# Two adapter layers, ternary convolutional feed-forward and a routed mixture of experts

A Trainium2 kernel in raw Bass, and a series of changes to it. Each change is traced through the code, then its result is given.

The main loop `ITER` runs `NB + 3` steps as a software pipeline: in step `i` the first adapter handles batch `i`, the up-projection and convolution batch `i - 1`, the ternary output batch `i - 2`, and the second adapter with the router batch `i - 3`. The tensor engine does matmuls and transposes into PSUM, the scalar and vector engines move and combine the results, and the Pool engine does small arithmetic and scatters token rows into `sent` by expert. The vector engine then builds a tile list, and a ring of `RING = 8` buffers carries 128-row tiles: the sync engine loads `xr[u]`, the engines compute one expert, and the Pool engine scatters `yr[u]` into `done`. Last, `done` is read back by token for the output. Buffers are reused singly, in twos or in rings, and explicit semaphores order the reuse across engines.

## The inputs

The reference program's inputs, by name, type and shape:

~~~text
x: float32 [8, 256, 256]
itok_B_0_8: int32 [8]
itok_B_0_6: int32 [8]
L0_cond_W1: float32 [10, 256, 64]
L0_cond_b1: float32 [10, 64]
L0_cond_W2: float32 [10, 64, 256]
L0_cond_b2: float32 [10, 256]
L0_cond_gamma: float32 [10, 256]
L0_cond_beta: float32 [10, 256]
L0_ffn_w1: float32 [1024, 256]
L0_ffn_conv_w: float32 [1024, 1, 3]
L0_ffn_conv_b: float32 [1024]
L0_ffn_w2: float32 [256, 1024]
L1_cond_down_w: float32 [8, 256, 128]
L1_cond_down_b: float32 [8, 128]
L1_cond_up_w: float32 [8, 128, 256]
L1_cond_up_b: float32 [8, 256]
L1_cond_ln_g: float32 [8, 256]
L1_cond_ln_b: float32 [8, 256]
L1_ffn_router_weight: float32 [16, 256]
L1_ffn_router_bias: float32 [16]
L1_ffn_w_gate: float32 [16, 128, 256]
L1_ffn_w_up: float32 [16, 128, 256]
L1_ffn_w_down: float32 [16, 256, 128]
~~~

## The kernel

This version passes the check below. Parts that the changes do not touch are left out, as marked.

~~~python
from contextlib import ExitStack
import concourse.bass as bass
from concourse import mybir
ALU = mybir.AluOpType
ACT = mybir.ActivationFunctionType
AX_X = mybir.AxisListType.X
F32 = mybir.dt.float32
BF16 = mybir.dt.bfloat16
I32 = mybir.dt.int32
U32 = mybir.dt.uint32
P = 128
MAGIC = 1.5 * 2.0 ** 23
LN_EPS = 1e-5
QUANT_MIN = 1e-5
QMAX = 127.0
INV_E = 0.36787944117144233
GROUPS, GROUPS_KEPT, TOP_K = 4, 2, 4
NEG_INF = -1e9
ROUTED_SCALE = 2.5
def build(nc, x, xT, id0, id1, l0_w1, l0_b1, l0_w2b2, l0_gamma, l0_beta, w1T, conv, w2T,
          l1_down, l1_down_b, l1_up, l1_up_b, l1_gamma, l1_beta, routerT, router_bias,
          gate_upT, downT, out, sent, done):
    NB, S, D = x.shape
    TOK = NB * S
    NT = TOK // P
    TB = S // P
    DK = D // P
    A0 = l0_w1.shape[2]
    A1 = l1_down.shape[2]
    F = w1T.shape[1]
    FC = F // P
    NP = FC // 2
    E = routerT.shape[1]
    HI = downT.shape[0]
    ROW = sent.shape[1]
    REGION = TOK + P
    HT = NT // 2
    HB = NB // 2
    assert A1 == P and HI == P and TB == 2 and DK == 2
    LIVE = (TOP_K * TOK + E * (P - 1)) // P
    RING = 8
    TILES = (LIVE + RING - 1) // RING * RING
    with ExitStack() as ctx:
        def sb(name, shape, dt=F32):
            return ctx.enter_context(nc.sbuf_tensor(name, shape, dt))
        def ps(name, cols):
            return ctx.enter_context(nc.psum_tensor(name, [P, cols], F32))
        def sem(name):
            return ctx.enter_context(nc.semaphore(name))
# ... lines 50 to 135 left out
        dest = sb("dest", [P, NT, TOP_K], I32)
        slot_id = sb("slot_id", [P, NT, TOP_K], I32)
        rows = sb("rows", [P, HT, TOP_K, ROW])
        pad = sb("pad", [P, ROW])
        cnt = sb("cnt", [1, 4, E])
        cnt_i = sb("cnt_i", [1, E], I32)
        zrow = sb("zrow", [1, E])
        tj = sb("tj", [1, TILES])
        t_mask, t_prod = (sbuf_s[n][0:1, :, :].rearrange("a c t -> a (c t)")[:, 0:TILES * E].rearrange(
            "a (t e) -> a t e", e=E) for n in range(2))
        t_f = sb("t_f", [1, 3, TILES])
        t_exp = sb("t_exp", [1, TILES], I32)
        t_row = sb("t_row", [1, TILES], I32)
        xr = [sbuf_s[n // 4][:, 2 * (n % 4):2 * (n % 4) + 2, :].rearrange("p a b -> p (a b)")[:, 0:ROW] for n in range(RING)]
        yr = [zb[:, n // 4, (n % 4) * D:(n % 4 + 1) * D] for n in range(RING)]
        xTe = [x1T[:, :, n * P:(n + 1) * P] for n in range(2)]
        sg = [yk[:, n, 0:HI] for n in range(2)]
        he = [ya[:, n, 0:HI] for n in range(2)]
        hTe = [za[:, n, 0:HI] for n in range(2)]
        slots = [rows[:, 2 * n:2 * n + 1, :, 0:D] for n in range(4)]
        s_const = sem("s_const"); s_ident = sem("s_ident"); s_iota = sem("s_iota")
        s_w1 = sem("s_w1"); s_w2 = sem("s_w2"); s_small = sem("s_small"); s_ew = sem("s_ew")
        s_x = [sem(f"s_in{n}") for n in range(2)]
        s_p0 = [sem(f"s_p0_{n}") for n in range(2)]
        s_p1 = [sem(f"s_p1_{n}") for n in range(2)]
        s_dve = sem("s_dve")
        s_wsum = sem("s_wsum"); s_wtot = sem("s_wtot"); s_tern = sem("s_tern")
        s_hT = sem("s_hT"); s_hr = sem("s_hr"); s_ya = sem("s_ya"); s_mva = sem("s_mva")
        s_rsa = sem("s_rsa"); s_q1 = sem("s_q1"); s_za = sem("s_za"); s_rb = sem("s_rb")
        s_zaT = sem("s_zaT"); s_qT = sem("s_qT"); s_rbT = sem("s_rbT"); s_deq = sem("s_deq")
        s_h = sem("s_h"); s_g = sem("s_g"); s_c0 = sem("s_c0"); s_tap = sem("s_tap"); s_silu = sem("s_silu")
        s_sT = sem("s_sT"); s_q2 = sem("s_q2"); s_zb = sem("s_zb"); s_zbT = sem("s_zbT")
        s_q2d = sem("s_q2d"); s_q2a = sem("s_q2a"); s_y2 = sem("s_y2"); s_x1 = sem("s_x1")
        s_x1b = sem("s_x1b"); s_x1T = sem("s_x1T"); s_x1Te = sem("s_x1Te"); s_zk = sem("s_zk")
        s_zr = sem("s_zr"); s_yk = sem("s_yk"); s_mvc = sem("s_mvc"); s_rsc = sem("s_rsc")
        s_xf = sem("s_xf"); s_xfT = sem("s_xfT"); s_xfTe = sem("s_xfTe"); s_rows = sem("s_rows")
        s_lgp = sem("s_lgp"); s_lg = sem("s_lg"); s_pool = sem("s_pool")
        s_ex = sem("s_ex"); s_mask = sem("s_mask"); s_pre = sem("s_pre"); s_dest = sem("s_dest")
        s_cnt = sem("s_cnt"); s_table = sem("s_table"); s_padr = sem("s_padr")
        s_sent = [sem(f"s_sent{n}") for n in range(HT)]
        s_pad = sem("s_pad")
        s_xr = [sem(f"s_xr{n}") for n in range(RING)]
        s_back = [sem(f"s_back{n}") for n in range(RING)]
        e_xT = sem("e_xT"); e_xTc = sem("e_xTc"); e_gu = sem("e_gu"); e_sg = sem("e_sg")
        e_h = sem("e_h"); e_hT = sem("e_hT"); e_hTc = sem("e_hTc"); e_y = sem("e_y"); e_yc = sem("e_yc"); e_turn = sem("e_turn")
        s_slots = [sem(f"s_slots{n}") for n in range(4)]
        s_sum = sem("s_sum"); s_out = [sem(f"s_out{n}") for n in range(4)]
        N_P0 = 6 * 16
        N_P1 = 6 * 16
        def seq(b):
            return b // 2 + 1
        block = ctx.enter_context(nc.Block())
        ITER = range(NB + 3)
        @block.sync
        def _(sp):
            sp.dma_start(zb[:, :, :].rearrange("p a b -> p (a b)"),
                         w1T.rearrange("(k p) f -> p k f", p=P)).then_inc(s_w1, 16)
            sp.dma_start(convs[:], conv).then_inc(s_small, 16)
# ... lines 194 to 196 left out
            def load_layer0(b):
                n = b % 2
                if b >= 2:
                    sp.wait_ge(s_ya, b - 1)
                    sp.wait_ge(s_q1, b - 1)
                sp.dma_start(xTb[n][:], xT[:, b * S:(b + 1) * S].rearrange("(k p) t -> p k t", p=P)).then_inc(s_x[n], 16)
                sp.dma_start(xs[:, TB * b:TB * b + TB, :], x[b].rearrange("(j p) d -> p j d", p=P)).then_inc(s_x[n], 16)
# ... lines 204 to 210 left out
            def load_layer1(b):
                n = b % 2
                if b >= 2:
                    sp.wait_ge(s_yk, b - 1)
                    sp.wait_ge(s_xf, b - 1)
                    sp.wait_ge(s_x1b, b - 1)
                r = sp.value_load(id1[0:1, b:b + 1], min_val=0, max_val=l1_down.shape[0] - 1)
# ... lines 218 to 235 left out
            sp.wait_ge(s_padr, 1)
            sp.dma_start(sent[E * REGION:E * REGION + P, :], pad[:]).then_inc(s_pad, 16)
            sp.wait_ge(s_cnt, 1)
            for e in range(E):
                c = sp.value_load(cnt_i[0:1, e:e + 1], min_val=0, max_val=TOK)
                sp.dma_start(sent[bass.ds(c + e * REGION, P), :], pad[:]).then_inc(s_pad, 16)
            sp.wait_ge(s_pad, 16 * (E + 1))
            for n in range(HT):
                sp.wait_ge(s_sent[n], 2 * TOP_K * 16)
            sp.wait_ge(s_table, 1)
            def load_tile(n, u, first):
                if not first:
                    sp.wait_ge(s_back[u], (n - u) * (16 // RING))
                r = sp.value_load(t_row[0:1, bass.ds(n, 1)], min_val=0, max_val=E * REGION)
                sp.dma_start(xr[u], sent[bass.ds(r, P), :]).then_inc(s_xr[u], 16)
            for u in range(RING):
                load_tile(u, u, True)
            with sp.Fori(1, TILES // RING) as i:
                for u in range(RING):
                    load_tile(i * RING + u, u, False)
            for u in range(RING):
                sp.wait_ge(s_back[u], 16 * (TILES // RING))
            for t in range(NT):
                if t >= 4:
                    sp.wait_ge(s_sum, t - 3)
                sp.dma_start(slots[t % 4], done[TOP_K * P * t:TOP_K * P * (t + 1), :].rearrange(
                    "(p a k) d -> p a k d", k=TOP_K, a=1)).then_inc(s_slots[t % 4], 16)
            for n in range(4):
                sp.wait_ge(s_out[n], 16 * (NT // 4))
        @block.gpsimd
        def _(pool):
            chain = [0]
            def link(ins):
                chain[0] += 1
                ins.then_inc(s_pool, 1)
                pool.wait_ge(s_pool, chain[0])
            pool.memset(ones[:], 1.0).then_inc(s_const, 1)
            pool.memset(gb[0][:], 0.0).then_inc(s_const, 1)
            pool.memset(gb[1][:], 0.0).then_inc(s_const, 1)
            pool.memset(hT[:], 1.0).then_inc(s_const, 1)
            pool.memset(ones_b[:], 1.0).then_inc(s_const, 1)
            pool.memset(half[:], -0.5).then_inc(s_const, 1)
            pool.memset(inv_e[:], INV_E).then_inc(s_const, 1)
            pool.memset(zrow[:], 0.0).then_inc(s_const, 1)
            link(pool.memset(ident[:], 0.0))
            pool.affine_select(out=ident[:], in_=ident[:], compare_op=ALU.not_equal, fill=1.0, base=0,
                               pattern=[[-1, P]], channel_multiplier=1).then_inc(s_ident, 1)
            link(pool.memset(before[:], 0.0))
            pool.affine_select(out=before[:], in_=before[:], compare_op=ALU.is_ge, fill=1.0, base=0,
                               pattern=[[-1, P]], channel_multiplier=1).then_inc(s_ident, 1)
            link(pool.memset(g_first[:], 0.0))
            for g in range(GROUPS):
                if g:
                    pool.memset(g_first[:, :, g, 0:g], 1.0).then_inc(s_const, 1)
            pool.iota(iota_e[:], pattern=[[1, E]], base=0, channel_multiplier=0,
                      allow_small_or_imprecise_dtypes=True).then_inc(s_iota, 1)
            pool.iota(iota_region[:], pattern=[[REGION, E]], base=0, channel_multiplier=0,
                      allow_small_or_imprecise_dtypes=True).then_inc(s_iota, 1)
            pool.iota(slot_id[:], pattern=[[P * TOP_K, NT], [1, TOP_K]], base=0,
                      channel_multiplier=TOP_K).then_inc(s_iota, 1)
            pool.iota(tj[:], pattern=[[1, TILES]], base=0, channel_multiplier=0,
                      allow_small_or_imprecise_dtypes=True).then_inc(s_iota, 1)
            link(pool.memset(pad[:], 0.0))
            pool.iota(pad[:, D:D + 1].bitcast(I32), pattern=[[0, 1]], base=TOK * TOP_K,
                      channel_multiplier=1).then_inc(s_padr, 1)
            def rstd(mv, out_, ready, b, signal):
                pool.wait_ge(ready, b + 1)
                link(pool.tensor_scalar(out_[:], mv[:, :, 1], LN_EPS, None, ALU.add))
                pool.tensor_tensor(out_[:], out_[:], half[:, 0:TB], op=ALU.pow).then_inc(signal, 1)
            for i in ITER:
                if i < NB:
                    rstd(mv_a, rstd_a, s_mva, i, s_rsa)
                b = i - 3
                if 0 <= b:
                    pool.wait_ge(s_x1, TB * (b + 1))
                    pool.wait_ge(s_p1[b % 2], N_P1 * seq(b))
                    for j in range(TB):
                        ins = pool.tensor_tensor(x1b[:, j, :], xs[:, TB * b + j, :], bup[b % 2][:], op=ALU.add)
                    ins.then_inc(s_x1b, 1)
                    rstd(mv_c, rstd_c, s_mvc, b, s_rsc)
                if i < NB:
                    pool.wait_ge(s_q1, i + 1)
                    if i:
                        pool.wait_ge(s_rbT, i)
                    for j in range(TB):
                        pool.tensor_scalar(rb[:, j, :], ones[:], q1[:, 2, j:j + 1], None, ALU.mult).then_inc(s_rb, 1)
                if 0 <= b:
                    if b % HB == HB - 1:
                        h = b // HB
                        pool.wait_ge(s_lg, b + 1)
                        pool.tensor_tensor(ex[:].rearrange("p t e -> p (t e)"), inv_e[:],
                                           lg[:, HT * h:HT * h + HT, :].rearrange("p t e -> p (t e)"),
                                           op=ALU.pow).then_inc(s_ex, 1)
                        pool.wait_ge(s_dest, h + 1)
                        pool.wait_ge(s_rows, NB // 2 * (h + 1))
                        for t in range(HT):
                            for k in range(TOP_K):
                                pool.indirect_dma_start(
                                    out=sent[:, :], in_=rows[:, t, k, :], in_offset=None,
                                    out_offset=bass.IndirectOffsetOnAxis(ap=dest[:, HT * h + t, k:k + 1], axis=0),
                                ).then_inc(s_sent[t], 16)
            last_slot = pool.to_reg(TOK * TOP_K - 1)
            def give_back(n, u):
                pool.wait_ge(e_yc, n + 1)
                pool.sem_inc(e_turn, 1)
                pool.indirect_dma_start(
                    out=done[:, :], in_=yr[u], in_offset=None,
                    out_offset=bass.IndirectOffsetOnAxis(ap=xr[u][:, D:D + 1].bitcast(I32), axis=0),
                    bounds_check=last_slot, oob_is_err=False).then_inc(s_back[u], 16)
            with pool.Fori(0, TILES // RING) as i:
                for u in range(RING):
                    give_back(i * RING + u, u)
        @block.tensor
        def _(pe):
            pe.wait_ge(s_const, 8 + GROUPS - 1)
            pe.wait_ge(s_ident, 2)
            pe.wait_ge(s_wsum, 2)
            pe.matmul(p_a[:, 0:2], ones[:], wstat[:], start=True, stop=True).then_inc(s_wtot, 1)
            def adapter0_hidden(b):
                pe.wait_ge(s_x[b % 2], 32 * seq(b))
                pe.wait_ge(s_p0[b % 2], N_P0 * seq(b))
                if b:
                    pe.wait_ge(s_deq, b)
                else:
                    pe.wait_ge(s_tern, 1)
                for k in range(DK):
                    ins = pe.matmul(p_a[0:A0, 0:S], w1b[b % 2][:, k, :], xTb[b % 2][:, k, :],
                                    start=k == 0, stop=k == DK - 1)
                ins.then_inc(s_hT, 1)
            def adapter0_out(b):
                pe.wait_ge(s_hr, b + 1)
                for j in range(TB):
                    ins = pe.matmul(p_a[:, j * D:(j + 1) * D], hT[:, j * P:(j + 1) * P], w2b[b % 2][:],
                                    start=True, stop=True)
                ins.then_inc(s_ya, 1)
            def adapter0_quant(b):
                pe.wait_ge(s_za, TB * (b + 1))
                for k in range(DK):
                    for j in range(TB):
                        ins = pe.transpose(p_a[:, k * S + j * P:k * S + (j + 1) * P], za[:, j, k * P:(k + 1) * P], ident[:])
                ins.then_inc(s_zaT, 1)
                pe.wait_ge(s_qT, b + 1)
                pe.wait_ge(s_rb, TB * (b + 1))
                for j in range(TB):
                    ins = pe.transpose(p_a[:, j * P:(j + 1) * P], rb[:, j, :], ident[:])
                ins.then_inc(s_rbT, 1)
            def up_pair(b, p):
                m = NP * b + p
# ... lines 384 to 386 left out
                if m >= 2:
                    pe.wait_ge(s_g, m - 1)
                for c in range(2):
                    ch = (2 * p + c) * P
# ... lines 391 to 394 left out
            def hidden_by_token(b):
                pe.wait_ge(s_silu, NP * (b + 1))
                if b:
                    pe.wait_ge(s_x1, TB * b)
                for c in range(FC):
                    for j in range(TB):
                        ins = pe.transpose(p_tok[:, j * F + c * P:j * F + (c + 1) * P],
                                           sbuf_s[b % 2][:, c, j * P:(j + 1) * P], ident[:])
                ins.then_inc(s_sT, 1)
            def quant_by_channel(b):
                pe.wait_ge(s_zb, TB * (b + 1))
                for p in range(NP):
                    for c in range(2):
                        for j in range(TB):
                            o = p * 2 * S + c * S + j * P
                            ch = (2 * p + c) * P
                            ins = pe.transpose(p_tok[:, o:o + P], zb[:, j, ch:ch + P], ident[:])
                    ins.then_inc(s_zbT, 1)
            def ffn_out(b):
                pe.wait_ge(s_q2d, NP // 2 * (b + 1))
                pe.wait_ge(s_q2a, NP // 2 * (b + 1))
                for j in range(TB):
                    for c in range(FC):
                        ins = pe.matmul(p_tok[:, j * D:(j + 1) * D], q2T[:, c, j * P:(j + 1) * P], ternary2[:, c, :],
                                        start=c == 0, stop=c == FC - 1)
                ins.then_inc(s_y2, 1)
            def adapter1_in(b):
                pe.wait_ge(s_x1, TB * (b + 1))
                if b:
                    pe.wait_ge(s_lg, b)
                if b == HB:
                    pe.wait_ge(s_dest, 1)
                for k in range(DK):
                    for j in range(TB):
                        ins = pe.transpose(p_c[:, k * S + j * P:k * S + (j + 1) * P],
                                           xs[:, TB * b + j, k * P:(k + 1) * P], ident[:])
                ins.then_inc(s_x1T, 1)
            def adapter1_hidden(b):
                pe.wait_ge(s_x1Te, b + 1)
                pe.wait_ge(s_p1[b % 2], N_P1 * seq(b))
                for k in range(DK):
                    ins = pe.matmul(p_c[:, 0:S], wdn[b % 2][:, k, :], x1T[:, k, :], start=k == 0, stop=k == DK - 1)
                ins.then_inc(s_zk, 1)
            def adapter1_out(b):
                pe.wait_ge(s_zr, b + 1)
                for j in range(TB):
                    ins = pe.matmul(p_c[:, j * D:(j + 1) * D], zk[:, j * P:(j + 1) * P], wup[b % 2][:],
                                    start=True, stop=True)
                ins.then_inc(s_yk, 1)
            def logits(b):
                pe.wait_ge(s_xf, b + 1)
                for k in range(DK):
                    for j in range(TB):
# ... lines 448 to 505 left out
            pe.wait_ge(s_ew, 32)
            pe.wait_ge(s_table, 1)
            def x_by_width(n, u):
                pe.wait_ge(s_xr[u], 16 * (n // RING + 1) if isinstance(n, int) else (n - u) * (16 // RING) + 16)
                if not (isinstance(n, int) and n < 2):
                    pe.wait_ge(e_xTc, n - 1)
                for k in range(DK):
                    ins = pe.transpose(p_pair[u % 2][:, k * P:(k + 1) * P], xr[u][:, k * P:(k + 1) * P], ident[:])
                ins.then_inc(e_xT, 1)
            def gate_and_up(n, u, e):
                pe.wait_ge(e_xTc, n + 1)
                if not (isinstance(n, int) and n < 2):
                    pe.wait_ge(e_h, n - 1)
                for k in range(DK):
                    ins = pe.matmul(p_tok[:, u % 2 * 512:u % 2 * 512 + 2 * HI], xTe[u % 2][:, k, :],
                                    gate_up[:, bass.ds(e, 1), k, :], start=k == 0, stop=k == DK - 1)
                ins.then_inc(e_gu, 1)
            def hidden_by_width(n, u):
                pe.wait_ge(e_h, n + 1)
                if not (isinstance(n, int) and n < 2):
                    pe.wait_ge(e_hTc, n - 1)
                pe.transpose((p_a, p_c)[u % 2][:, 0:P], he[u % 2], ident[:]).then_inc(e_hT, 1)
            def expert_out(n, u, e):
                pe.wait_ge(e_hTc, n + 1)
                if not (isinstance(n, int) and n < 2):
                    pe.wait_ge(e_yc, n - 1)
                pe.matmul(p_tok[:, 1024 + u % 2 * 512:1024 + u % 2 * 512 + D], hTe[u % 2],
                          down[:, bass.ds(e, 1), :], start=True, stop=True).then_inc(e_y, 1)
            def expert_of(n):
                return pe.value_load(t_exp[0:1, bass.ds(n, 1)], min_val=0, max_val=E - 1)
            def step(n, u, last=False):
                if not (last and n + 1 >= TILES):
                    x_by_width(n + 1, (u + 1) % RING)
                if not (last and n >= TILES):
                    gate_and_up(n, u, expert_of(n))
                if not (isinstance(n, int) and (n < 1 or n > TILES)):
                    hidden_by_width(n - 1, (u - 1) % RING)
                if not (isinstance(n, int) and n < 2):
                    expert_out(n - 2, (u - 2) % RING, expert_of(n - 2))
            x_by_width(0, 0)
            for n in range(RING):
                step(n, n)
            with pe.Fori(1, TILES // RING - 1) as i:
                for u in range(RING):
                    step(i * RING + u, u)
            for n in range(TILES - RING, TILES + 2):
                step(n, n % RING, last=True)
        @block.scalar
        def _(act):
            def copy(o, i_):
                return act.activation(o, i_, ACT.Copy)
            def conv_centre(b, p):
                m = NP * b + p
                act.wait_ge(s_g, m + 1)
                if m == 0:
                    act.wait_ge(s_small, 48)
                if m >= 2:
                    act.wait_ge(s_silu, m - 1)
                for c in range(2):
                    ch = 2 * p + c
                    ins = act.activation(cb[m % 2][:, c, :], gb[m % 2][:, c, 1:S + 1], ACT.Identity,
                                         bias=convs[:, ch, 3:4], scale=convs[:, ch, 1:2])
                ins.then_inc(s_c0, 1)
            def silu(m):
                b, p = m // NP, m % NP
                act.wait_ge(s_tap, m + 1)
                if p == 0 and b >= 2:
                    act.wait_ge(s_sT, b - 1)
                if m == NP:
                    act.wait_ge(s_tern, 2)
                act.activation(sbuf_s[b % 2][:, 2 * p:2 * p + 2, :], cb[m % 2][:], ACT.Silu).then_inc(s_silu, 1)
            for i in ITER:
                b1, b2, b3 = i - 1, i - 2, i - 3
                for p in range(NP):
# ... lines 580 to 593 left out
                    if p == 1 and 0 <= b2 < NB:
                        act.wait_ge(s_q2, b2 + 1)
                        if b2:
                            act.wait_ge(s_zbT, NP * b2)
                        else:
                            act.wait_ge(s_tern, 1)
# ... lines 600 to 602 left out
                    if p == 2 and i < NB:
                        act.wait_ge(s_q1, i + 1)
                        if i:
                            act.wait_ge(s_zaT, i)
                        for j in range(TB):
                            act.activation(za[:, j, :], ya[:, j, :], ACT.Identity,
                                           bias=MAGIC, scale=q1[:, 1, j:j + 1]).then_inc(s_za, 1)
                    if p == 2 and 0 <= b2 < NB:
                        for q in range(NP // 2, NP):
                            act.wait_ge(s_zbT, NP * b2 + q + 1)
                            act.activation(q2T[:, 2 * q:2 * q + 2, :], p_tok[:, q * 512:(q + 1) * 512].rearrange(
                                "p (c t) -> p c t", c=2), ACT.Identity, bias=-MAGIC).then_inc(s_q2a, 1)
                    if p == 3 and i < NB:
                        act.wait_ge(s_zaT, i + 1)
                        if i >= 2:
                            act.wait_ge(s_h, NP * (i - 1))
                        act.activation(qT[i % 2][:].rearrange("p k t -> p (k t)"), p_a[:, :], ACT.Identity,
                                       bias=-MAGIC).then_inc(s_qT, 1)
                    if p == 3 and 0 <= b3:
                        act.wait_ge(s_xfT, b3 + 1)
                        copy(xfT[:].rearrange("p k t -> p (k t)"), p_c[:, :]).then_inc(s_xfTe, 1)
                        for j in range(TB):
                            t = TB * b3 + j
                            if t >= HT:
                                act.wait_ge(s_sent[t % HT], TOP_K * 16)
                            ins = copy(rows[:, t % HT, :, 0:D], xf[:, j:j + 1, :].to_broadcast([P, TOP_K, D]))
                        ins.then_inc(s_rows, 1)
            def x_copy(n, u):
                act.wait_ge(e_xT, n + 1)
                if not (isinstance(n, int) and n < 2):
                    act.wait_ge(e_gu, n - 1)
                copy(xTe[u % 2], p_pair[u % 2][:, 0:D].rearrange("p (k t) -> p k t", k=DK)).then_inc(e_xTc, 1)
            def gate(n, u):
                act.wait_ge(e_gu, n + 1)
                if not (isinstance(n, int) and n < 2):
                    act.wait_ge(e_h, n - 1)
                act.activation(sg[u % 2], p_tok[:, u % 2 * 512:u % 2 * 512 + HI], ACT.Silu).then_inc(e_sg, 1)
# ... lines 640 to 655 left out
        def _(dve):
            chain = [0]
            def mark(ins):
                chain[0] += 1
                ins.then_inc(s_dve, 1)
                return chain[0]
            def link(ins):
                dve.wait_ge(s_dve, mark(ins))
            w1f = zb[:, :, :].rearrange("p a b -> p (a b)")
            w2f = sbuf_s[1][:, :, :].rearrange("p a b -> p (a b)")
            dve.wait_ge(s_w1, 16)
            dve.tensor_reduce(wstat[:, 0:1], w1f, AX_X, ALU.add, apply_absolute_value=True).then_inc(s_wsum, 1)
            dve.wait_ge(s_w2, 16)
            dve.tensor_reduce(wstat[:, 1:2], w2f, AX_X, ALU.add, apply_absolute_value=True).then_inc(s_wsum, 1)
            dve.wait_ge(s_wtot, 1)
            link(dve.tensor_scalar(wmean[:], p_a[:, 0:2], 1.0 / (F * D), QUANT_MIN, ALU.mult, ALU.max))
            link(dve.reciprocal(wscale[:], wmean[:]))
            link(dve.tensor_scalar(wdeq[:], wmean[:], 1.0 / QMAX, None, ALU.mult))
            for n, (w, o) in enumerate(((w1f, ternary1), (w2f, ternary2))):
                link(dve.tensor_scalar(w, w, wscale[:, n:n + 1], 1.0, ALU.mult, ALU.min))
                link(dve.tensor_scalar(w, w, -1.0, MAGIC, ALU.max, ALU.add))
                dve.tensor_scalar(o[:].rearrange("p a b -> p (a b)"), w, MAGIC, None, ALU.subtract).then_inc(s_tern, 1)
            def stats(y, bn, mv, ready):
                for j in range(TB):
                    n = mark(dve.bn_stats(bn[:, j, :], y[:, j, :]))
                dve.wait_ge(s_dve, n)
                for j in range(TB):
                    ins = dve.bn_aggr(mv[:, j, :], bn[:, j, :])
                ins.then_inc(ready, 1)
            def norm(y, o, mv, rs, ga, be):
                for j in range(TB):
                    n = mark(dve.scalar_tensor_tensor(y[:, j, :], y[:, j, :], mv[:, j, 0:1], ga[:], ALU.subtract, ALU.mult))
                dve.wait_ge(s_dve, n)
                for j in range(TB):
                    ins = dve.scalar_tensor_tensor(o[:, j, :], y[:, j, :], rs[:, j:j + 1], be[:], ALU.mult, ALU.add)
                return ins
            def scales(q, deq, signal):
                link(dve.tensor_scalar(q[:, 3, :], q[:, 0, :], QUANT_MIN, None, ALU.max))
                link(dve.reciprocal(q[:, 0, :], q[:, 3, :]))
                dve.tensor_scalar(q[:, 2, :], q[:, 3, :], deq, None, ALU.mult)
                dve.tensor_scalar(q[:, 1, :], q[:, 0, :], QMAX, None, ALU.mult).then_inc(signal, 1)
            def adapter0_residual(b):
                dve.wait_ge(s_ya, b + 1)
                if b:
                    dve.wait_ge(s_za, TB * b)
                link(dve.tensor_tensor(ya[:].rearrange("p j d -> p (j d)"), p_a[:, :],
                                       xs[:, TB * b:TB * b + TB, :].rearrange("p j d -> p (j d)"), ALU.add))
                stats(ya, bn_a, mv_a, s_mva)
            def adapter0_norm(b):
                dve.wait_ge(s_rsa, b + 1)
                if b:
                    dve.wait_ge(s_rb, TB * b)
                link(norm(ya, ya, mv_a, rstd_a, ga0[b % 2], be0[b % 2]))
                link(dve.tensor_reduce(q1[:, 0, :], ya[:], AX_X, ALU.max, apply_absolute_value=True))
                scales(q1, wdeq[:, 0:1], s_q1)
            def dequant_pair(m):
                b = m // NP
                dve.wait_ge(s_h, m + 1)
                if m == 0:
                    dve.wait_ge(s_const, 8 + GROUPS - 1)
                if m % NP == 0:
                    dve.wait_ge(s_deq, b + 1)
                if m >= 2:
                    dve.wait_ge(s_c0, m - 1)
                    dve.wait_ge(s_tap, m - 1)
                dve.tensor_tensor(gb[m % 2][:, :, 1:S + 1], p_pair[m % 2][:, :].rearrange("p (c t) -> p c t", c=2),
                                  deq_bc[b % 2][:].rearrange("p (a t) -> p a t", a=1).to_broadcast([P, 2, S]),
                                  ALU.mult).then_inc(s_g, 1)
            def conv_sides(m):
                dve.wait_ge(s_c0, m + 1)
                dve.wait_ge(s_g, m + 1)
                marks = []
                for c in range(2):
                    ch = 2 * (m % NP) + c
                    marks.append(mark(dve.scalar_tensor_tensor(cb[m % 2][:, c, :], gb[m % 2][:, c, 0:S], convs[:, ch, 0:1],
                                                               cb[m % 2][:, c, :], ALU.mult, ALU.add)))
                for c in range(2):
                    ch = 2 * (m % NP) + c
                    dve.wait_ge(s_dve, marks[c])
                    ins = dve.scalar_tensor_tensor(cb[m % 2][:, c, :], gb[m % 2][:, c, 2:S + 2], convs[:, ch, 2:3],
                                                   cb[m % 2][:, c, :], ALU.mult, ALU.add)
                ins.then_inc(s_tap, 1)
            def hidden_scales(b):
                dve.wait_ge(s_sT, b + 1)
                link(dve.tensor_reduce(q2[:, 0, :], p_tok[:, :].rearrange("p (j f) -> p j f", j=TB), AX_X, ALU.max,
                                       apply_absolute_value=True))
                scales(q2, wdeq[:, 1:2], s_q2)
            def route(h):
# ... lines 744 to 767 left out
                def wide(a):
                    return a[:].rearrange("p t (g a) -> p (t g) a", a=1).to_broadcast([P, HT * GROUPS, per])
# ... lines 770 to 787 left out
                link(dve.reciprocal(wsum[:], wsum[:]))
                dve.wait_ge(s_rows, NB // 2 * h) if h else None
                if h:
                    for t in range(HT):
                        dve.wait_ge(s_sent[t], TOP_K * 16)
                link(dve.scalar_tensor_tensor(rows[:, :, :, D + 1], wk[:], ROUTED_SCALE,
                                              wsum[:].rearrange("p (t a) -> p t a", a=1).to_broadcast([P, HT, TOP_K]), ALU.mult, ALU.mult))
# ... lines 795 to 803 left out
            def expert_tiles():
                link(dve.tensor_copy(cnt[:, 0, :], p_c[0:1, HT * E:HT * E + E]))
                dve.tensor_copy(cnt_i[:], cnt[:, 0, :]).then_inc(s_cnt, 1)
                link(dve.tensor_scalar(cnt[:, 1, :], cnt[:, 0, :], 1.0 / P, 0.5 - 0.5 / P, ALU.mult, ALU.add))
                link(dve.tensor_scalar(cnt[:, 1, :], cnt[:, 1, :], MAGIC, None, ALU.add))
                link(dve.tensor_scalar(cnt[:, 1, :], cnt[:, 1, :], MAGIC, None, ALU.subtract))
                dve.tensor_scalar(cnt[:, 3, :], cnt[:, 1, :], -float(P), float(REGION), ALU.mult, ALU.add)
                link(dve.tensor_tensor_scan(cnt[:, 2, :], cnt[:, 1, :], zrow[:], 0.0, ALU.add, ALU.add))
            def tile_list():
                full = [1, TILES, E]
                link(dve.tensor_tensor(t_mask, tj[:].rearrange("p (t a) -> p t a", a=1).to_broadcast(full),
                                       cnt[:, 2:3, :].to_broadcast(full), ALU.is_ge))
                link(dve.tensor_reduce(t_f[:, 0, :], t_mask, AX_X, ALU.add))
                link(dve.tensor_scalar(t_f[:, 0, :], t_f[:, 0, :], float(E - 1), None, ALU.min))
                link(dve.tensor_tensor(t_prod, t_mask, cnt[:, 3:4, :].to_broadcast(full), ALU.mult))
                link(dve.tensor_reduce(t_f[:, 1, :], t_prod, AX_X, ALU.add))
                link(dve.scalar_tensor_tensor(t_f[:, 1, :], tj[:], float(P), t_f[:, 1, :], ALU.mult, ALU.add))
                link(dve.tensor_scalar(t_f[:, 1, :], t_f[:, 1, :], float(E * REGION), None, ALU.min))
                link(dve.tensor_copy(t_exp[:], t_f[:, 0, :]))
                dve.tensor_copy(t_row[:], t_f[:, 1, :]).then_inc(s_table, 1)
            for i in ITER:
                b1, b2, b3 = i - 1, i - 2, i - 3
                for p in range(NP):
                    m = NP * b1 + p
                    if 0 <= b1 < NB:
                        dequant_pair(m)
                    if 0 <= m - 1 < NP * NB:
                        conv_sides(m - 1)
                    if p == 0:
                        if i < NB:
                            adapter0_residual(i)
                        if 0 <= b2 < NB:
                            hidden_scales(b2)
                    if p == 1:
                        if 0 <= b3:
                            dve.wait_ge(s_yk, b3 + 1)
                            if b3:
                                dve.wait_ge(s_xf, b3)
                            dve.wait_ge(s_x1b, b3 + 1)
                            link(dve.tensor_tensor(yk[:].rearrange("p j d -> p (j d)"), p_c[:, :],
                                                   x1b[:].rearrange("p j d -> p (j d)"), ALU.add))
                            stats(yk, bn_c, mv_c, s_mvc)
                        if i < NB:
                            adapter0_norm(i)
                    if p == 2:
                        if 0 <= b2 < NB:
                            for q in range(NP // 2):
                                dve.wait_ge(s_zbT, NP * b2 + q + 1)
                                dve.tensor_scalar(q2T[:, 2 * q:2 * q + 2, :], p_tok[:, q * 512:(q + 1) * 512].rearrange(
                                    "p (c t) -> p c t", c=2), MAGIC, None, ALU.subtract).then_inc(s_q2d, 1)
                        if 0 <= b3:
                            dve.wait_ge(s_rsc, b3 + 1)
                            if b3:
                                dve.wait_ge(s_xfT, b3)
                                dve.wait_ge(s_rows, b3)
                            norm(yk, xf, mv_c, rstd_c, ga1[b3 % 2], be1[b3 % 2]).then_inc(s_xf, 1)
                    if p == 3:
                        if 0 <= b2 < NB:
                            dve.wait_ge(s_y2, b2 + 1)
                            for j in range(TB):
                                t = TB * b2 + j
                                dve.scalar_tensor_tensor(xs[:, t, :], p_tok[:, j * D:(j + 1) * D], q2[:, 2, j:j + 1],
                                                         xs[:, t, :], ALU.mult, ALU.add).then_inc(s_x1, 1)
                        if i < NB:
                            dve.wait_ge(s_rbT, i + 1)
                            if i >= 2:
                                dve.wait_ge(s_g, NP * (i - 1))
                            dve.tensor_copy(deq_bc[i % 2][:], p_a[:, 0:S]).then_inc(s_deq, 1)
                        if 0 <= b3:
                            dve.wait_ge(s_lgp, b3 + 1)
                            dve.tensor_copy(lg[:, TB * b3:TB * b3 + TB, :].rearrange("p t e -> p (t e)"),
                                            p_c[:, 0:TB * E]).then_inc(s_lg, 1)
                            if b3 % HB == HB - 1:
                                route(b3 // HB)
            tile_list()
            def hidden(n, u):
                dve.wait_ge(e_sg, n + 1)
                dve.wait_ge(s_xr[u], 16 * (n // RING + 1) if isinstance(n, int) else (n - u) * (16 // RING) + 16)
                if not (isinstance(n, int) and n < 2):
                    dve.wait_ge(e_hT, n - 1)
                dve.scalar_tensor_tensor(he[u % 2], sg[u % 2], xr[u][:, D + 1:D + 2],
                                         p_tok[:, u % 2 * 512 + HI:u % 2 * 512 + 2 * HI], ALU.mult, ALU.mult).then_inc(e_h, 1)
            def hidden_copy(n, u):
                dve.wait_ge(e_hT, n + 1)
                if not (isinstance(n, int) and n < 2):
                    dve.wait_ge(e_y, n - 1)
                dve.tensor_copy(hTe[u % 2], (p_a, p_c)[u % 2][:, 0:P]).then_inc(e_hTc, 1)
            def out_copy(n, u):
                dve.wait_ge(e_y, n + 1)
                if not (isinstance(n, int) and n < RING):
                    dve.wait_ge(s_back[u], 16 * (n // RING) if isinstance(n, int) else (n - u) * (16 // RING))
                dve.tensor_copy(yr[u], p_tok[:, 1024 + u % 2 * 512:1024 + u % 2 * 512 + D]).then_inc(e_yc, 1)
            def step(n, u):
                if not (isinstance(n, int) and n >= TILES):
                    hidden(n, u)
                if not (isinstance(n, int) and (n < 1 or n > TILES)):
                    hidden_copy(n - 1, (u - 1) % RING)
                if not (isinstance(n, int) and n < 2):
                    out_copy(n - 2, (u - 2) % RING)
            for n in range(2 * RING):
# ... lines 904 to 915 left out
def kernel(**inputs):
# ... lines 917 to 921 left out
    F, D = i["L0_ffn_w1"].shape
    conv = _np.concatenate([i["L0_ffn_conv_w"][:, 0, :], i["L0_ffn_conv_b"][:, None]], axis=1)
    E = i["L1_ffn_w_gate"].shape[0]
    NB, S, _ = i["x"].shape
# ... lines 926 to 952 left out
    args = [nc.dram_tensor(k, v.shape, _mybir.dt.from_np(v.dtype), kind="ExternalInput").ap() for k, v in arrays.items()]
    args.append(nc.dram_tensor("out_0", i["x"].shape, f32, kind="ExternalOutput").ap())
    args.append(nc.dram_tensor("sent", (E * (NB * S + 128) + 128, D + 2), f32, kind="Internal").ap())
    args.append(nc.dram_tensor("done", (4 * NB * S, D), f32, kind="Internal").ap())
# ... lines 957 to 960 left out
~~~

## The check

Each version is built for the chip and then run in the instruction-level simulator with its race detector on. The run must end, and the outputs must be finite and agree with the reference within bounds. A version can fail by a data race (a PSUM bank conflict among them), a semaphore race, a deadlock, NaN or inf, wrong values, a read of memory that it has not written, or a refusal by the build. The simulator fills memory that was never written with NaN and refuses most reads of bytes that still belong to an earlier tile.

## Change 1, to the kernel above

~~~diff
--- before.py
+++ after.py
@@ -717,7 +717,6 @@
                     dve.wait_ge(s_deq, b + 1)
                 if m >= 2:
                     dve.wait_ge(s_c0, m - 1)
-                    dve.wait_ge(s_tap, m - 1)
                 dve.tensor_tensor(gb[m % 2][:, :, 1:S + 1], p_pair[m % 2][:, :].rearrange("p (c t) -> p c t", c=2),
                                   deq_bc[b % 2][:].rearrange("p (a t) -> p a t", a=1).to_broadcast([P, 2, S]),
                                   ALU.mult).then_inc(s_g, 1)
~~~

The change removes from `dequant_pair` the wait on `s_tap`, leaving `s_c0` as its only wait tied to the earlier use of `gb[m % 2]`. Two things are to be checked: whether the reads of `gb[m % 2]` in `conv_sides(m - 2)` are finished before `dequant_pair(m)` overwrites it, and whether `s_c0` at `m - 1` covers the reads in `conv_centre` of pair `m - 2`.

`conv_sides` issues four `scalar_tensor_tensor` instructions on the vector engine. The two that read `gb[m % 2][:, c, 0:S]` are marked and waited for on `s_dve`. The two that read `gb[m % 2][:, c, 2:S + 2]` are not, and the second of them carries `s_tap`. At `i = 1`, `p = 2`, the engine issues `dequant_pair(2)` and `conv_sides(1)`; `b2` is -1 and `b3` is -2, so the rest of that pass is empty. Next, at `p = 3`, comes `dequant_pair(3)`, which writes columns 1 to 256 of both halves of `gb[1]`. Its waits are `s_h` at 4 and `s_c0` at 2, and neither counts a `conv_sides` instruction. The Trainium skill's page "VectorE: DVE Perf Modes" says that the drain between two vector instructions is no data fence.

`conv_centre` adds one to `s_c0` per pair, on its second activation, so 2 covers its reads for pairs 0 and 1. `conv_sides(1)` itself starts on that same count, so the count precedes its reads. The write to `gb[1]` races with the read of `gb[1][:, 0, 2:S + 2]`.

Verdict: it fails with a data race.

Result: the version failed with a data race.

~~~text
RaceCondition: Single-core race (core 0)
WRITE(gb1) without proper synchronization with prior op READ(gb1) which is DVE instruction #50, but this WRITE is only synchronized with DVE instructions through #49.
Prior Instruction I-4567 : DVE TensorScalarPtr wait:S[s_dve]>=28 out=[dt.float32@cb1_set:[[512, 128], [1, 256]]] in=[dt.float32@gb1_set+2:[[516, 128], [1, 256]], dt.float32@convs_set+10:[[32, 128], [1, 1]], dt.float32@cb1_set:[[512, 128], [1, 256]]] op0=AluOpType.mult reverse0=False op1=AluOpType.add reverse1=False apply_transpose=False is_tensor_scalar_addr=False is_scalar_tensor_tensor=True is_tensor_tensor_scan=False negate_second_output=False 
[cut]
~~~

## Change 2, to the kernel above

~~~diff
--- before.py
+++ after.py
@@ -837,8 +837,6 @@
                     if p == 1:
                         if 0 <= b3:
                             dve.wait_ge(s_yk, b3 + 1)
-                            if b3:
-                                dve.wait_ge(s_xf, b3)
                             dve.wait_ge(s_x1b, b3 + 1)
                             link(dve.tensor_tensor(yk[:].rearrange("p j d -> p (j d)"), p_c[:, :],
                                                    x1b[:].rearrange("p j d -> p (j d)"), ALU.add))
@@ -866,8 +864,6 @@
                                                          xs[:, t, :], ALU.mult, ALU.add).then_inc(s_x1, 1)
                         if i < NB:
                             dve.wait_ge(s_rbT, i + 1)
-                            if i >= 2:
-                                dve.wait_ge(s_g, NP * (i - 1))
                             dve.tensor_copy(deq_bc[i % 2][:], p_a[:, 0:S]).then_inc(s_deq, 1)
                         if 0 <= b3:
                             dve.wait_ge(s_lgp, b3 + 1)
~~~

The change removes two vector-engine waits: `s_xf` before `yk` is rewritten, and `s_g` before `deq_bc[i % 2]` is rewritten. Two things are to be checked: whether the remaining waits order the previous batch's `norm` reads of `yk` before the new sum is written, and whether they order the `dequant_pair` reads of `deq_bc[i % 2]` for batch `i - 2` before the copy.

`norm(yk, xf, ...)` for batch `b3 - 1` runs at `p == 2` of step `i - 1`. At `p == 3` of that same step the vector engine updates `xs` for batch `i - 3`, which is `b3`, and those two instructions bring `s_x1` to `TB * (b3 + 1)`. The Trainium skill's page "PSUM — Partial Sum Buffer" states that VectorE's queue is strict FIFO, so at that count the `norm` ahead of them is finished. The Pool engine waits for `s_x1` at `TB * (b + 1)` before it makes `x1b`, and the vector engine waits for `s_x1b` at `b3 + 1` before it writes `yk`. That remaining wait orders the reads.

`dequant_pair` for batch `i - 2` covers pairs `NP * (i - 2)` to `NP * (i - 1) - 1`, one `s_g` each, in step `i - 1`. At `p == 0` of step `i`, `conv_sides` is called with pair `NP * (i - 1) - 1` and waits for `s_g` at one more, `NP * (i - 1)`. The copy into `deq_bc[i % 2]` comes at `p == 3`, so every read has been counted before it.

Verdict: it passes the check.

Result: the version passed the check.

## Change 3, to the kernel above

~~~diff
--- before.py
+++ after.py
@@ -144,7 +144,7 @@
         t_mask, t_prod = (sbuf_s[n][0:1, :, :].rearrange("a c t -> a (c t)")[:, 0:TILES * E].rearrange(
             "a (t e) -> a t e", e=E) for n in range(2))
         t_f = sb("t_f", [1, 3, TILES])
-        t_exp = sb("t_exp", [1, TILES], I32)
+        t_exp = sb("t_exp", [1, 2 + TILES], I32)
         t_row = sb("t_row", [1, TILES], I32)
         xr = [sbuf_s[n // 4][:, 2 * (n % 4):2 * (n % 4) + 2, :].rearrange("p a b -> p (a b)")[:, 0:ROW] for n in range(RING)]
         yr = [zb[:, n // 4, (n % 4) * D:(n % 4 + 1) * D] for n in range(RING)]
@@ -182,8 +182,12 @@
         s_sum = sem("s_sum"); s_out = [sem(f"s_out{n}") for n in range(4)]
         N_P0 = 6 * 16
         N_P1 = 6 * 16
+        N_CONST = 9 + GROUPS - 1
         def seq(b):
             return b // 2 + 1
+        def registers(eng, table, first, count, most):
+            return nc.values_load_multi_w_load_instructions(
+                table[0:1, bass.ds(first, count)], engines=(eng.engine,), min_val=0, max_val=most)[1]
         block = ctx.enter_context(nc.Block())
         ITER = range(NB + 3)
         @block.sync
@@ -277,6 +281,7 @@
             pool.memset(half[:], -0.5).then_inc(s_const, 1)
             pool.memset(inv_e[:], INV_E).then_inc(s_const, 1)
             pool.memset(zrow[:], 0.0).then_inc(s_const, 1)
+            pool.memset(t_exp[:], 0).then_inc(s_const, 1)
             link(pool.memset(ident[:], 0.0))
             pool.affine_select(out=ident[:], in_=ident[:], compare_op=ALU.not_equal, fill=1.0, base=0,
                                pattern=[[-1, P]], channel_multiplier=1).then_inc(s_ident, 1)
@@ -347,7 +352,7 @@
                     give_back(i * RING + u, u)
         @block.tensor
         def _(pe):
-            pe.wait_ge(s_const, 8 + GROUPS - 1)
+            pe.wait_ge(s_const, N_CONST)
             pe.wait_ge(s_ident, 2)
             pe.wait_ge(s_wsum, 2)
             pe.matmul(p_a[:, 0:2], ones[:], wstat[:], start=True, stop=True).then_inc(s_wtot, 1)
@@ -531,25 +536,28 @@
                     pe.wait_ge(e_yc, n - 1)
                 pe.matmul(p_tok[:, 1024 + u % 2 * 512:1024 + u % 2 * 512 + D], hTe[u % 2],
                           down[:, bass.ds(e, 1), :], start=True, stop=True).then_inc(e_y, 1)
-            def expert_of(n):
-                return pe.value_load(t_exp[0:1, bass.ds(n, 1)], min_val=0, max_val=E - 1)
-            def step(n, u, last=False):
+            def step(n, u, e, last=False):
                 if not (last and n + 1 >= TILES):
                     x_by_width(n + 1, (u + 1) % RING)
                 if not (last and n >= TILES):
-                    gate_and_up(n, u, expert_of(n))
+                    gate_and_up(n, u, e[u + 2])
                 if not (isinstance(n, int) and (n < 1 or n > TILES)):
                     hidden_by_width(n - 1, (u - 1) % RING)
                 if not (isinstance(n, int) and n < 2):
-                    expert_out(n - 2, (u - 2) % RING, expert_of(n - 2))
+                    expert_out(n - 2, (u - 2) % RING, e[u])
             x_by_width(0, 0)
+            e = registers(pe, t_exp, 0, RING + 2, E - 1)
             for n in range(RING):
-                step(n, n)
+                step(n, n, e)
             with pe.Fori(1, TILES // RING - 1) as i:
+                e = registers(pe, t_exp, i * RING, RING + 2, E - 1)
                 for u in range(RING):
-                    step(i * RING + u, u)
-            for n in range(TILES - RING, TILES + 2):
-                step(n, n % RING, last=True)
+                    step(i * RING + u, u, e)
+            e = registers(pe, t_exp, TILES - RING, RING + 2, E - 1)
+            for n in range(TILES - RING, TILES):
+                step(n, n % RING, e, last=True)
+            for u in range(2):
+                step(TILES + u, u, e[RING:], last=True)
         @block.scalar
         def _(act):
             def copy(o, i_):
@@ -712,7 +720,7 @@
                 b = m // NP
                 dve.wait_ge(s_h, m + 1)
                 if m == 0:
-                    dve.wait_ge(s_const, 8 + GROUPS - 1)
+                    dve.wait_ge(s_const, N_CONST)
                 if m % NP == 0:
                     dve.wait_ge(s_deq, b + 1)
                 if m >= 2:
@@ -819,7 +827,7 @@
                 link(dve.tensor_reduce(t_f[:, 1, :], t_prod, AX_X, ALU.add))
                 link(dve.scalar_tensor_tensor(t_f[:, 1, :], tj[:], float(P), t_f[:, 1, :], ALU.mult, ALU.add))
                 link(dve.tensor_scalar(t_f[:, 1, :], t_f[:, 1, :], float(E * REGION), None, ALU.min))
-                link(dve.tensor_copy(t_exp[:], t_f[:, 0, :]))
+                link(dve.tensor_copy(t_exp[:, 2:], t_f[:, 0, :]))
                 dve.tensor_copy(t_row[:], t_f[:, 1, :]).then_inc(s_table, 1)
             for i in ITER:
                 b1, b2, b3 = i - 1, i - 2, i - 3
~~~

The change loads expert numbers into registers `RING + 2` at a time, shifts `t_exp` by two zeroed leading entries, and raises the `s_const` threshold to `N_CONST`. Two things are to be checked: whether `e[u + 2]`, `e[u]` and `e[RING:]` name the right tile's expert in every `step`, and whether the `t_exp` memset is ordered before the vector engine's copy and the tensor engine's loads.

`t_exp` now has `2 + TILES` entries, and `t_exp[:, 2:]` receives the list, so tile `n` sits at entry `n + 2`. `registers(pe, t_exp, i * RING, RING + 2, E - 1)` makes `e[k]` entry `i * RING + k`. For `n = i * RING + u`, `e[u + 2]` is tile `n` and `e[u]` is tile `n - 2`. The first call starts at 0, and its two zero entries go unused because `expert_out` is skipped for `n < 2`. The last call starts at `TILES - RING`, and its tenth value is entry `TILES + 1`, the final one. In the tail, `e[RING:][u]` is entry `TILES + u`, which is tile `TILES + u - 2`. Every index names the right expert.

The Pool engine now issues nine counted memsets up to `t_exp`, plus `GROUPS - 1` on `g_first`, 12 in all, and `N_CONST` is 12. The vector engine waits for all 12 in `dequant_pair(0)`, well before `tile_list` copies into `t_exp`. `link` waits for that copy before `s_table` rises, and the tensor engine waits for `s_table` before its first `registers` call.

Verdict: it passes the check.

Result: the version passed the check.

## Change 4, on top of change 3

~~~diff
--- before.py
+++ after.py
@@ -247,16 +247,14 @@
             for n in range(HT):
                 sp.wait_ge(s_sent[n], 2 * TOP_K * 16)
             sp.wait_ge(s_table, 1)
-            def load_tile(n, u, first):
-                if not first:
-                    sp.wait_ge(s_back[u], (n - u) * (16 // RING))
-                r = sp.value_load(t_row[0:1, bass.ds(n, 1)], min_val=0, max_val=E * REGION)
-                sp.dma_start(xr[u], sent[bass.ds(r, P), :]).then_inc(s_xr[u], 16)
-            for u in range(RING):
-                load_tile(u, u, True)
+            def load_tile(u, row):
+                sp.dma_start(xr[u], sent[bass.ds(row, P), :]).then_inc(s_xr[u], 16)
+            for u, row in enumerate(registers(sp, t_row, 0, RING, E * REGION)):
+                load_tile(u, row)
             with sp.Fori(1, TILES // RING) as i:
-                for u in range(RING):
-                    load_tile(i * RING + u, u, False)
+                for u, row in enumerate(registers(sp, t_row, i * RING, RING, E * REGION)):
+                    sp.wait_ge(s_back[u], i * 16)
+                    load_tile(u, row)
             for u in range(RING):
                 sp.wait_ge(s_back[u], 16 * (TILES // RING))
             for t in range(NT):
~~~

The change makes the sync engine load eight `t_row` entries into registers per lap and waits on `s_back[u]` for `i * 16` before each reload. Two things are to be checked: whether `i * 16` on `s_back[u]` means the previous tile in `xr[u]` has been given back, and whether all eight registers hold their own finished `t_row` values until each DMA is issued.

`give_back(n, u)` adds 16 to `s_back[u]` once per lap. The Trainium skill's page "DMA: Bandwidth & Descriptors" says that only the full 16 means all data has landed. Laps 0 to `i - 1` give exactly `i * 16`, and the scatter of lap `i` cannot add early, because its tile is the one loaded after this wait. That scatter also follows `e_yc`, behind the tensor engine's transposes and the `hidden` read of `xr[u]`. At `i * 16` the tile `(i - 1) * RING + u` has therefore been given back.

`sp.wait_ge(s_table, 1)` precedes both `registers` calls, and `s_table` rises on the very instruction that writes `t_row`, so all `TILES` entries are final. Lap `i` reads entries `i * RING` to `i * RING + 7`, and the last lap ends at `TILES - 1`. One call returns eight values, and `enumerate` pairs each with its own `u`. The next call stands after the eighth `load_tile`, and the sequencer holds each `s_back[u]` wait before it dispatches the DMA, so no value is replaced before its use.

Verdict: it passes the check.

Result: the version passed the check.

## Change 5, on top of change 4

~~~diff
--- before.py
+++ after.py
@@ -152,6 +152,7 @@
         sg = [yk[:, n, 0:HI] for n in range(2)]
         he = [ya[:, n, 0:HI] for n in range(2)]
         hTe = [za[:, n, 0:HI] for n in range(2)]
+        home = sb("home", [P, RING], I32)
         slots = [rows[:, 2 * n:2 * n + 1, :, 0:D] for n in range(4)]
         s_const = sem("s_const"); s_ident = sem("s_ident"); s_iota = sem("s_iota")
         s_w1 = sem("s_w1"); s_w2 = sem("s_w2"); s_small = sem("s_small"); s_ew = sem("s_ew")
@@ -178,6 +179,7 @@
         s_back = [sem(f"s_back{n}") for n in range(RING)]
         e_xT = sem("e_xT"); e_xTc = sem("e_xTc"); e_gu = sem("e_gu"); e_sg = sem("e_sg")
         e_h = sem("e_h"); e_hT = sem("e_hT"); e_hTc = sem("e_hTc"); e_y = sem("e_y"); e_yc = sem("e_yc"); e_turn = sem("e_turn")
+        e_home = sem("e_home")
         s_slots = [sem(f"s_slots{n}") for n in range(4)]
         s_sum = sem("s_sum"); s_out = [sem(f"s_out{n}") for n in range(4)]
         N_P0 = 6 * 16
@@ -253,7 +255,7 @@
                 load_tile(u, row)
             with sp.Fori(1, TILES // RING) as i:
                 for u, row in enumerate(registers(sp, t_row, i * RING, RING, E * REGION)):
-                    sp.wait_ge(s_back[u], i * 16)
+                    sp.wait_ge(e_home, (i - 1) * RING + u + 1)
                     load_tile(u, row)
             for u in range(RING):
                 sp.wait_ge(s_back[u], 16 * (TILES // RING))
@@ -343,7 +345,7 @@
                 pool.sem_inc(e_turn, 1)
                 pool.indirect_dma_start(
                     out=done[:, :], in_=yr[u], in_offset=None,
-                    out_offset=bass.IndirectOffsetOnAxis(ap=xr[u][:, D:D + 1].bitcast(I32), axis=0),
+                    out_offset=bass.IndirectOffsetOnAxis(ap=home[:, u:u + 1], axis=0),
                     bounds_check=last_slot, oob_is_err=False).then_inc(s_back[u], 16)
             with pool.Fori(0, TILES // RING) as i:
                 for u in range(RING):
@@ -889,6 +891,9 @@
                     dve.wait_ge(e_hT, n - 1)
                 dve.scalar_tensor_tensor(he[u % 2], sg[u % 2], xr[u][:, D + 1:D + 2],
                                          p_tok[:, u % 2 * 512 + HI:u % 2 * 512 + 2 * HI], ALU.mult, ALU.mult).then_inc(e_h, 1)
+                if not (isinstance(n, int) and n < RING):
+                    dve.wait_ge(s_back[u], 16 * (n // RING) if isinstance(n, int) else (n - u) * (16 // RING))
+                dve.tensor_copy(home[:, u:u + 1], xr[u][:, D:D + 1].bitcast(I32)).then_inc(e_home, 1)
             def hidden_copy(n, u):
                 dve.wait_ge(e_hT, n + 1)
                 if not (isinstance(n, int) and n < 2):
@@ -896,8 +901,6 @@
                 dve.tensor_copy(hTe[u % 2], (p_a, p_c)[u % 2][:, 0:P]).then_inc(e_hTc, 1)
             def out_copy(n, u):
                 dve.wait_ge(e_y, n + 1)
-                if not (isinstance(n, int) and n < RING):
-                    dve.wait_ge(s_back[u], 16 * (n // RING) if isinstance(n, int) else (n - u) * (16 // RING))
                 dve.tensor_copy(yr[u], p_tok[:, 1024 + u % 2 * 512:1024 + u % 2 * 512 + D]).then_inc(e_yc, 1)
             def step(n, u):
                 if not (isinstance(n, int) and n >= TILES):
~~~

The change copies slot numbers from `xr[u]` into `home`, scatters by `home`, reloads `xr[u]` on `e_home`, and moves the `s_back[u]` wait from `out_copy` to `hidden`. Two things are to be checked: whether every read of `xr[u]` is finished when `e_home` reaches the awaited count, and whether `e_yc` and `s_back[u]` order writes of `home[:, u:u + 1]` and `yr[u]` against the scatter.

`hidden(n, u)` reads column `D + 1` of `xr[u]`, then copies column `D` into `home[:, u:u + 1]` and adds one to `e_home`. Tiles pass in order, so `e_home` at `(i - 1) * RING + u + 1` means that tile `(i - 1) * RING + u` has been copied. The `he` read stands ahead of that copy on the vector engine's strict FIFO queue. The tensor engine's transposes came earlier still: `hidden` waits for `e_sg`, which follows `e_gu`, `e_xTc` and `e_xT` of the same tile. The scatter now reads `home`, so no read of `xr[u]` is left when the sync engine reloads it.

Before tile `n` is copied into `home`, `hidden` waits for `s_back[u]` at `16 * (n // RING)`, which counts the scatters of slot `u` up to tile `n - 8`. That scatter read both `home[:, u:u + 1]` and `yr[u]`. `out_copy(n)` runs two steps after `hidden(n)` on the same queue, so its write of `yr[u]` lies behind that wait too. `e_yc` at `n + 1` comes from `out_copy(n)`, behind the `home` copy, so the scatter finds both buffers filled.

Verdict: it passes the check.

Result: the version passed the check.

## Change 6, to the kernel above

~~~diff
--- before.py
+++ after.py
@@ -837,8 +837,6 @@
                     if p == 1:
                         if 0 <= b3:
                             dve.wait_ge(s_yk, b3 + 1)
-                            if b3:
-                                dve.wait_ge(s_xf, b3)
                             dve.wait_ge(s_x1b, b3 + 1)
                             link(dve.tensor_tensor(yk[:].rearrange("p j d -> p (j d)"), p_c[:, :],
                                                    x1b[:].rearrange("p j d -> p (j d)"), ALU.add))
~~~

The change removes the vector engine's wait on `s_xf` before it writes a new batch's sum into `yk`. Two things are to be checked: whether `s_yk` at `b3 + 1` implies that the previous batch's `norm` has finished with `yk`, and whether that `norm` has also finished reading `mv_c` before `stats` rewrites it.

`adapter1_out(b3)` brings `s_yk` to `b3 + 1`, and its batch enters the second adapter in `adapter1_in(b3)`, which waits for `s_x1` at `TB * (b3 + 1)`. The Pool engine waits for the same count before it makes the `x1b` that the remaining `s_x1b` wait covers. The vector engine reaches that count at `p == 3` of step `i - 1`, when it updates `xs` for batch `b3`. The `norm` of batch `b3 - 1` was issued at `p == 2` of that step, ahead on a strict FIFO queue. Its reads of `yk` are finished before the new sum is written.

`norm` reads `mv_c` in its first pass, as `mv[:, j, 0:1]` for `j` of 0 and 1. It keeps the mark of the second instruction in `n` and runs `dve.wait_ge(s_dve, n)` before its second pass, which reads `rs` instead. The Pool engine's `rstd` reads `mv[:, :, 1]` under `link` before it signals `s_rsc`, and `norm` waited for that signal. Both readers are done before `stats` reaches `bn_aggr` for batch `b3`.

Verdict: it passes the check.

Result: the version passed the check.
